# A change to a kernel

A Trainium2 kernel in Tile for eight cores. Each change is traced through the code before it is run; then its result is given, and at the end why.

## The inputs

From the reference program:

~~~python
kernel_name = 'mk_seq_postln_d1_jaxref_r4_d4c86f'
_drawn_inputs = setup_float32
def setup_float32(seed: int=0):
    np.random.seed(seed)
    _w = jnp.asarray
    def _L0_attn_setup():
        import jax, jax.numpy as jnp
        import numpy as np
        B, T, D = (2, 512, 1024)
        H = 32
        HKV = 1
        HD = D // H
        key = jax.random.key(0)
        ks = jax.random.split(key, 9)
        s = lambda fan_in: 1.0 / np.sqrt(fan_in)
        return {'x': jax.random.normal(ks[0], (B, T, D), dtype=jnp.float32), 'wq_w': jax.random.normal(ks[1], (H * HD, D), dtype=jnp.float32) * s(D), 'wq_b': jax.random.normal(ks[2], (H * HD,), dtype=jnp.float32) * 0.02, 'wk_w': jax.random.normal(ks[3], (HKV * HD, D), dtype=jnp.float32) * s(D), 'wk_b': jax.random.normal(ks[4], (HKV * HD,), dtype=jnp.float32) * 0.02, 'wv_w': jax.random.normal(ks[5], (HKV * HD, D), dtype=jnp.float32) * s(D), 'wv_b': jax.random.normal(ks[6], (HKV * HD,), dtype=jnp.float32) * 0.02, 'wo_w': jax.random.normal(ks[7], (D, H * HD), dtype=jnp.float32) * s(H * HD), 'wo_b': jax.random.normal(ks[8], (D,), dtype=jnp.float32) * 0.02}
    _L0_attn_in = _L0_attn_setup()
    def _L0_ffn_setup():
        import jax, jax.numpy as jnp
        import numpy as np
        FP8_MAX = 448.0
        EPS = 1e-12
        key = jax.random.key(0)
        kx, kw = jax.random.split(key)
        x = jax.random.normal(kx, (8, 512, 1024), dtype=jnp.float32)
        weight = jax.random.normal(kw, (1024, 1024), dtype=jnp.float32) * 0.02
        return {'x': x, 'weight': weight}
    _L0_ffn_in = _L0_ffn_setup()
    _d = {'L0_attn_x': _L0_attn_in['x'], 'L0_attn_wq_w': _L0_attn_in['wq_w'], 'L0_attn_wq_b': _L0_attn_in['wq_b'], 'L0_attn_wk_w': _L0_attn_in['wk_w'], 'L0_attn_wk_b': _L0_attn_in['wk_b'], 'L0_attn_wv_w': _L0_attn_in['wv_w'], 'L0_attn_wv_b': _L0_attn_in['wv_b'], 'L0_attn_wo_w': _L0_attn_in['wo_w'], 'L0_attn_wo_b': _L0_attn_in['wo_b'], 'L0_ffn_weight': _L0_ffn_in['weight']}
    _x0 = _d['L0_attn_x']
    _d['L0_attn_x'] = jax.random.normal(jax.random.fold_in(jax.random.key(0), 1), (2, 2048, 1024), dtype=_x0.dtype)
    del _x0
    return _d
def setup_float32(seed=0):
    import zlib
    import numpy as np
    out = dict(_drawn_inputs(seed))
    spreads = {}
    factors = {'L0_attn_wq_b': 31.818, 'L0_attn_wk_b': 64.0, 'L0_attn_wo_b': 3.015}
    for name, (base, spread) in spreads.items():
        noise = np.random.default_rng([zlib.crc32(name.encode()), seed]).standard_normal(out[name].shape)
        drawn = base * np.exp(spread * noise) if base else spread * noise
        out[name] = jnp.asarray(drawn.astype(out[name].dtype))
    for name, factor in factors.items():
        out[name] = (out[name] * factor).astype(out[name].dtype)
    return out
def setup_inputs():
    return {k: jnp.asarray(v).astype(jnp.bfloat16) for k, v in setup_float32(0).items()}
~~~

## The kernel

This version passes the check below.

~~~python
from concourse import bass, mybir
from concourse.libnrt import PhysicalAddress, get_dma_mask_from_physical
from concourse.replica_groups import logical_to_physical_core_id
BF = mybir.dt.bfloat16
F32 = mybir.dt.float32
ACTF = mybir.ActivationFunctionType
ALU = mybir.AluOpType
ENG = mybir.EngineType
AX = mybir.AxisListType
D, H, HD, NT = 1024, 32, 32, 512
EPS = 1e-5
PE_NS = 1 / 1.95
TILES = [3, 1, 0, 2]
ALL8 = [list(range(8))]
def input_shard_spec():
    eight = ("core_a", "core_b", "hbm")
    return {"L0_attn_x": ("core_a", None, None),
            "L0_attn_wo_w": (None, eight)}
def kernel(tc, ins, outs):
    nc = tc.nc
    PSUM = bass.MemoryType.PSUM
    with tc.tile_pool(name="const", bufs=1) as cp, \
         tc.tile_pool(name="pt", bufs=5) as ptp, \
         tc.tile_pool(name="work", bufs=2) as wp, \
         tc.tile_pool(name="ps_s", bufs=2, space=PSUM) as ps_s, \
         tc.tile_pool(name="ps_a", bufs=1, space=PSUM) as ps_a, \
         tc.tile_pool(name="ps_m", bufs=1, space=PSUM) as ps_m, \
         tc.manual_schedule(engines={ENG.PE, ENG.Activation, ENG.DVE, ENG.Pool, ENG.SP}):
        body(tc, nc, ins, outs[0], cp, ptp, wp, ps_s, ps_a, ps_m)
def body(tc, nc, ins, out, cp, ptp, wp, ps_s, ps_a, ps_m):
    startup = tc.tile_pool(name="startup", bufs=1)
    sp = startup.__enter__()
    x = ins["L0_attn_x"]
    wq, bq = ins["L0_attn_wq_w"], ins["L0_attn_wq_b"]
    wk, bk = ins["L0_attn_wk_w"], ins["L0_attn_wk_b"]
    wv, bv = ins["L0_attn_wv_w"], ins["L0_attn_wv_b"]
    wo, bo = ins["L0_attn_wo_w"], ins["L0_attn_wo_b"]
    wf = ins["L0_ffn_weight"]
    def after(dma, dep, why):
        tc.add_manual_dep(dma.ins, dep.ins.name,
                          mybir.DependencyInfo(mybir.DependencyClass.Sync, mybir.DependencyReason.DATA), reason=why)
    pid_s = nc.sync.partition_id()
    c_s = nc.sync.snap(pid_s % 4)
    wkvn = sp.tile([64, D], BF, name="wkvn")
    nc.scalar.dma_start(out=wkvn[0:32, :], in_=wk[:, :])
    nc.scalar.dma_start(out=wkvn[32:64, :], in_=wv[:, :])
    xr = x[0].rearrange("(j c) d -> c j d", c=4)
    xnat = sp.tile([128, 4, D], BF, name="xnat")
    for a in range(4):
        nc.sync.dma_start(out=xnat[:, a, :],
                          in_=xr[bass.ds(c_s, 1), a * 128:(a + 1) * 128, :].rearrange("o j d -> (o j) d"))
    wqn = sp.tile([128, 3, D], BF, name="wqn")
    nc.sync.dma_start(out=wqn[:, 0:2, :], in_=wq[0:256, :].rearrange("(h p) d -> p h d", p=128))
    nc.sync.dma_start(out=wqn[:, 2, :], in_=wq[bass.ds(pid_s * 128, 128), :])
    bnat = sp.tile([32, 128], BF, name="bnat")
    ident = cp.tile([128, 128], BF, name="ident")
    ones = cp.tile([128, 512], BF, name="ones")
    nc.vector.memset(ones[:], 1.0)
    nc.vector.memset(ident[:], 1.0)
    nc.vector.memset(bnat[:], 0.0)
    row = lambda b: b[:].rearrange("(o p) -> o p", o=1)
    nc.scalar.dma_start(out=bnat[16:17, 0:32], in_=row(bk))
    nc.scalar.dma_start(out=bnat[16:17, 32:64], in_=row(bv))
    nc.scalar.dma_start(out=bnat[0:8, :], in_=bq[:].rearrange("(h p) -> h p", p=128))
    nc.scalar.dma_start(out=bnat[8:16, :], in_=bo[:].rearrange("(h p) -> h p", p=128))
    nc.scalar.preload_act_table_set("natural_log_exp_and_others")
    nc.gpsimd.affine_select(out=ident[:], in_=ident[:], pattern=[[-1, 128]], compare_op=ALU.is_equal,
                            fill=0.0, base=0, channel_multiplier=1)
    m4 = sp.tile([32, 4, 128], BF, name="m4")
    nc.vector.memset(m4[:], 1.0)
    nc.gpsimd.affine_select(out=m4[:].rearrange("j c (e i) -> j c e i", e=4),
                            in_=m4[:].rearrange("j c (e i) -> j c e i", e=4),
                            pattern=[[1, 4], [-1, 4], [-4, 32]], compare_op=ALU.is_ge,
                            fill=0.0, base=0, channel_multiplier=4)
    pd = [cp.tile([128, 4, 4, 4, 128], BF, name=f"pd{i}") for i in range(2)]
    def zero_pd(eng, i):
        for e in range(1, 4):
            eng.memset(pd[i][:, e, :, :, 0:32 * e], 0.0)
    zero_pd(nc.gpsimd, 0)
    pid_v = nc.vector.partition_id()
    c_v = nc.vector.snap(pid_v % 4)
    b_v = nc.vector.snap(pid_v // 4)
    msel = sp.tile([32, 128], BF, name="msel")
    nc.vector.tensor_copy(msel[:], m4[:, bass.ds(c_v, 1), :].rearrange("j o p -> j (o p)"))
    warm = ps_s.tile([128, 512], F32, name="warm", tag="s")
    def warmup(n):
        for i in range(n):
            nc.tensor.matmul(warm[:], ones[:, 0:128], ones[:], start=True, stop=True)
    warmup(8)
    wkvT = sp.tile([128, 8, 64], BF, name="wkvT")
    biasT = cp.tile([128, 32], F32, name="biasT")
    mask = cp.tile([128, 32], BF, name="mask")
    pt = ps_a.tile([128, 8, 64], BF, name="tpa", tag="a")
    for d in range(8):
        nc.tensor.transpose(pt[:, d, :], wkvn[:, d * 128:(d + 1) * 128], ident[0:64, 0:64])
    nc.vector.tensor_copy(wkvT[:], pt[:])
    warmup(4)
    xT = sp.tile([128, 8, NT], BF, name="xT")
    kvl = sp.tile([64, NT], BF, name="kvl")
    pkv = ps_m.tile([64, 512], F32, name="pkv", tag="m")
    tps = []
    def kv_mm(a):
        cs = slice(a * 128, (a + 1) * 128)
        for d in range(8):
            nc.tensor.matmul(pkv[:, cs], wkvT[:, d, :], xT[:, d, cs], start=(d == 0), stop=(d == 7))
    tp1 = ps_s.tile([128, 3, 8, 128], BF, name="tp", tag="s")
    tp2 = None
    for a in range(4):
        if a == 3:
            tp2 = ps_s.tile([128, 3, 8, 128], BF, name="tp2", tag="s")
        pt = tp1[:, a, :, :] if a < 3 else tp2[:, 0, :, :]
        for d in range(8):
            nc.tensor.transpose(pt[:, d, :], xnat[:, a, d * 128:(d + 1) * 128], ident[:])
        cs = slice(a * 128, (a + 1) * 128)
        nc.vector.tensor_copy(xT[:, 0:5, cs], pt[:, 0:5, :])
        nc.scalar.copy(xT[:, 5:8, cs], pt[:, 5:8, :])
        if a:
            kv_mm(a - 1)
        else:
            warmup(4)
        if a == 3:
            pt = ps_a.tile([128, 64], BF, name="tpb", tag="a")
            nc.tensor.transpose(pt[:, 0:32], bnat[:], ident[0:32, 0:32])
            nc.tensor.transpose(pt[:, 32:64], msel[:], ident[0:32, 0:32])
            nc.vector.tensor_copy(biasT[:], pt[:, 0:32])
            nc.vector.tensor_copy(mask[:], pt[:, 32:64])
    kv_mm(3)
    kv_evac = nc.vector.tensor_scalar(kvl[:], pkv[:], biasT[0:64, 16:17], None, op0=ALU.add)
    wqTl = sp.tile([128, 3, 8, 128], BF, name="wqTl")
    tq = [ps_a.tile([128, 8, 128], BF, name="tpq", tag="a")[:], tp2[:, 1, :, :], tp2[:, 2, :, :]]
    for k in (0, 2, 1):
        for d in range(8):
            nc.tensor.transpose(tq[k][:, d, :], wqn[:, k, d * 128:(d + 1) * 128], ident[:])
        (nc.scalar.copy if k == 1 else nc.vector.tensor_copy)(wqTl[:, k, :, :], tq[k])
    wqT = sp.tile([128, 8, 8, 128], BF, name="wqT")
    kva = sp.tile([64, 8, NT], BF, name="kva")
    with tc.collective(replica_groups=ALL8, shared_outs=[wqT[:], kva[:]], sems=2) as cc:
        s0, s1 = cc.sems
        i0 = cc.remote_dma_broadcast_einops(kva[:], kvl[:], remote_sem=s0, repeat="R p f -> S p R f")
        i1 = cc.remote_dma_broadcast_einops(wqT[:].rearrange("p r d h -> p r (d h)"),
                                            wqTl[:, 2, :, :].rearrange("p d h -> p (d h)"),
                                            remote_sem=s1, repeat="R p f -> S p R f")
        cc.wait_inc(s0, i0, acquire=[kva[:]])
        cc.wait_inc(s1, i1, acquire=[wqT[:]])
    qT = cp.tile([128, 8, NT], BF, name="qT")
    xbT = cp.tile([128, 8, NT], BF, name="xbT")
    kT = cp.tile([128, 16, 4, 32], BF, name="kT")
    vT = sp.tile([32, 16, 4, 32], BF, name="vT")
    vv = cp.tile([128, 16, 33], BF, name="vv")
    nc.vector.memset(vv[:, :, 32:33], 1.0)
    def pieces(mms, per, hold):
        out_, cur, cols, first = [], [], 0, True
        for i, (c, f) in enumerate(mms):
            cur.append(f)
            cols += c
            if cols >= per or i == len(mms) - 1:
                lastp = i == len(mms) - 1
                out_.append((cols * PE_NS, first, hold if lastp else 0, (lambda fs=cur: [f() for f in fs])))
                cur, cols, first = [], 0, False
        return out_
    def run(items):
        for it in items:
            it[3]()
    tail = [None]
    def mtile(shape, dtype, name):
        if tail[0] is None:
            return ps_m.tile(shape, dtype, name=name, tag="m")
        tail[0] += 1
        return (ps_m, ps_s, ps_s)[tail[0] % 3].tile(shape, dtype, name=name, tag="mss"[tail[0] % 3])
    def wq_l(h, d):
        return wqTl[:, h, d, :] if h < 2 else wqT[:, h, d, :]
    def qa_items(h0, nh, alt=False):
        st = {}
        cs = slice(TILES[0] * 128, TILES[0] * 128 + 128)
        def mm(k, d):
            if k == 0 and d == 0:
                st["pq"] = ps_a.tile([128, nh, 128], F32, name="pq", tag="a") if alt else mtile([128, nh, 128], F32, "pq")
            nc.tensor.matmul(st["pq"][:, k, :], wq_l(h0 + k, d), xT[:, d, cs], start=(d == 0), stop=(d == 7))
            if k == nh - 1 and d == 7:
                nc.vector.tensor_tensor(qT[:, h0:h0 + nh, cs], st["pq"][:],
                                        biasT[:, h0:h0 + nh].unsqueeze(2).to_broadcast([128, nh, 128]), op=ALU.add)
        return pieces([(128, lambda k=k, d=d: mm(k, d)) for k in range(nh) for d in range(8)], 512, 600)
    def qb_items(h):
        st = {}
        lo, hi = (0, 384) if TILES[0] == 3 else (128, 512)
        def mm(d):
            if d == 0:
                st["pq"] = mtile([128, 384], F32, "pq")
            nc.tensor.matmul(st["pq"][:], wq_l(h, d), xT[:, d, lo:hi], start=(d == 0), stop=(d == 7))
            if d == 7:
                nc.vector.tensor_scalar(qT[:, h, lo:hi], st["pq"][:], biasT[:, h:h + 1], None, op0=ALU.add)
        return pieces([(384, lambda d=d: mm(d)) for d in range(8)], 384, 600)
    woT = cp.tile([128, 8, D], BF, name="woT")
    def wo_items():
        st = {}
        def tr(d):
            if d == 0:
                st["p"] = mtile([128, 8, 128], BF, "tpo")
            nc.tensor.transpose(st["p"][:, d, :], won[:, d, :], ident[:])
            if d == 7:
                woS = sp.tile([128, D], BF, name="woS")
                woC = sp.tile([128, D], BF, name="woC")
                sm = sp.tile([128, 2], F32, name="wsum")
                nc.vector.tensor_copy(woS[:], st["p"][:].rearrange("p d h -> p (d h)"))
                nc.vector.reduce_sum(sm[:, 0:1], woS[:], axis=AX.X)
                nc.vector.tensor_scalar(sm[:, 1:2], sm[:, 0:1], 1.0 / D, None, op0=ALU.mult)
                nc.vector.tensor_scalar(woC[:], woS[:], sm[:, 1:2], None, op0=ALU.subtract)
                with tc.collective(replica_groups=ALL8, shared_outs=[woT[:]], sems=1) as cc:
                    (recv,) = cc.sems
                    inc = cc.remote_dma_broadcast_einops(woT[:], woC[:], remote_sem=recv, repeat="R p f -> S p R f")
                    cc.wait_inc(recv, inc, acquire=[woT[:]])
        return pieces([(128, lambda d=d: tr(d)) for d in range(8)], 512, 900)
    def xmean_pre(eng=None):
        for o in range(8):
            nc.gpsimd.tensor_scalar(xbT[:, o, :], xT[:, o, :], biasT[:, 8 + o:9 + o], None, op0=ALU.add)
        xs = sp.tile([128, NT], F32, name="xs")
        nc.gpsimd.tensor_tensor(xs[:], xbT[:, 0, :], xbT[:, 1, :], op=ALU.add)
        for o in range(2, 8):
            nc.gpsimd.tensor_tensor(xs[:], xs[:], xbT[:, o, :], op=ALU.add)
        xs16 = sp.tile([128, 2, NT], BF, name="xs16")
        nc.gpsimd.tensor_copy(xs16[:, 0, :], xs[:])
        nc.gpsimd.tensor_tensor(xs16[:, 1, :], xs[:], xs16[:, 0, :], op=ALU.subtract)
        return xs16
    def xmean_items():
        def f():
            p = mtile([128, 512], F32, "pk")
            for k in range(2):
                nc.tensor.matmul(p[:], ones[:, 0:128], xs16[:, k, :], start=(k == 0), stop=(k == 1))
            xm = sp.tile([128, NT], BF, name="xm")
            nc.vector.tensor_scalar(xm[:], p[:], 1.0 / D, None, op0=ALU.mult)
            for o in range(8):
                nc.gpsimd.tensor_tensor(xbT[:, o, :], xbT[:, o, :], xm[:], op=ALU.subtract)
        return [(525.0, True, 900, f)]
    delayed = []
    now = [0]
    def delay(n, f):
        delayed.append((now[0] + n, f))
    def post_items(t, A):
        last = t == TILES[-1]
        qs = slice(t * 128, (t + 1) * 128)
        st = {}
        hsplit = 6 if last else 8
        def tr(h):
            if h == 0:
                st["AT"] = wp.tile([128, 8, 128], BF, name="AT", tag="AT")
            if h in (0, hsplit):
                st["h0"] = h
                st["p"] = mtile([128, 8, 128], BF, "tpt")
            nc.tensor.transpose(st["p"][:, h - st["h0"], :], A[:, h * 128:(h + 1) * 128], ident[:])
            if h in (hsplit - 1, 7):
                nc.vector.tensor_copy(st["AT"][:, st["h0"]:h + 1, :], st["p"][:, 0:h + 1 - st["h0"], :])
        def wom(ob, k, h, h0, h1):
            o = ob * 4 + k
            if k == 0 and h == h0:
                st["p"] = mtile([128, 4, 128], F32, "pk")
                if ob == 0 and h1 == 8:
                    st["hT"] = wp.tile([128, 8, 128], BF, name="hT", tag="hT")
                    st["hs"] = wp.tile([128, 8, 128], BF, name="hs", tag="hs")
            nc.tensor.matmul(st["p"][:, k, :], woT[:, h, o * 128:(o + 1) * 128], st["AT"][:, h, :],
                             start=(h == h0), stop=(h == h1 - 1))
            if k == 3 and h == h1 - 1:
                os = slice(ob * 4, ob * 4 + 4)
                if h1 < 8:
                    if ob == 0:
                        st["hP"] = cp.tile([128, 8, 128], F32, name="hP")
                    nc.vector.tensor_tensor(st["hP"][:, os, :], st["p"][:], xbT[:, os, qs], op=ALU.add)
                    return
                hT, hs = st["hT"], st["hs"]
                nc.vector.tensor_tensor(hT[:, os, :], st["p"][:], st["hP"][:, os, :] if last else xbT[:, os, qs],
                                        op=ALU.add)
                if last:
                    nc.scalar.activation(hs[:, os, :], hT[:, os, :], ACTF.Square)
                else:
                    nc.gpsimd.tensor_tensor(hs[:, os, :], hT[:, os, :], hT[:, os, :], op=ALU.mult)
        def half(n, i):
            hT = st["hT"]
            if i == 0:
                st["p%d" % n] = mtile([128, 512], F32, "pk")
                if n == 0:
                    if not last:
                        st["u"] = wp.tile([128, D], F32, name="u", tag="u")
                    st["bs"] = wp.tile([128, 2, 6], F32, name="bs", tag="bs")
                    st["s"] = wp.tile([128, 8], F32, name="sm", tag="sm")
            p = st["p%d" % n]
            if i < 8:
                nc.tensor.matmul(p[:], hT[:, i, :], wfn[:, i, n * 512:(n + 1) * 512],
                                 start=(i == 0), stop=False, skip_group_check=True)
            else:
                d = i - 8
                nc.tensor.matmul(p[:, d * 128:(d + 1) * 128], hT[:, 4 * n + d, :], ident[:],
                                 start=False, stop=(d == 3), skip_group_check=True)
            if i == 11:
                if last:
                    nc.vector.bn_stats(st["bs"][:, n, :], p[:])
                else:
                    us = st["u"][:, n * 512:(n + 1) * 512]
                    nc.vector.tensor_copy(us, p[:])
                    nc.vector.bn_stats(st["bs"][:, n, :], us)
        def stats():
            ps = mtile([128, 1], F32, "pst")
            for d in range(8):
                nc.tensor.matmul(ps[:], st["hs"][:, d, :], ones[:, 0:1], start=(d == 0), stop=(d == 7))
            nc.vector.tensor_scalar(st["s"][:, 0:1], ps[:], 1.0 / D, EPS, op0=ALU.mult, op1=ALU.add)
        def fin():
            s = st["s"]
            mv = wp.tile([128, 2], F32, name="mv", tag="mv")
            nc.vector.bn_aggr(mv[:], st["bs"][:])
            nc.vector.scalar_tensor_tensor(s[:, 1:2], s[:, 0:1], EPS, mv[:, 1:2], op0=ALU.mult, op1=ALU.add)
            def act():
                nc.scalar.activation(s[:, 2:3], s[:, 1:2], ACTF.Ln)
                nc.scalar.activation(s[:, 3:4], s[:, 2:3], ACTF.Exp, scale=-0.5)
                y = wp.tile([128, D], BF, name="y", tag="y")
                if last:
                    nc.vector.scalar_tensor_tensor(s[:, 4:5], mv[:, 0:1], -1.0, s[:, 3:4], op0=ALU.mult, op1=ALU.mult)
                    nc.vector.tensor_scalar(y[:, 0:512], st["p0"][:], mv[:, 0:1], s[:, 3:4],
                                            op0=ALU.subtract, op1=ALU.mult)
                    nc.scalar.activation(y[:, 512:1024], st["p1"][:], ACTF.Identity, bias=s[:, 4:5], scale=s[:, 3:4])
                    send(y, t * 128, 2)
                else:
                    nc.vector.tensor_scalar(y[:], st["u"][:], mv[:, 0:1], s[:, 3:4], op0=ALU.subtract, op1=ALU.mult)
                    send(y, t * 128, 1)
            delay(0 if last else 2, act)
        trs = lambda h0, h1: pieces([(128, lambda h=h: tr(h)) for h in range(h0, h1)], 512, 600)
        wos = lambda ob, h0, h1: pieces([(128, lambda k=k, h=h: wom(ob, k, h, h0, h1)) for k in range(4)
                                         for h in range(h0, h1)], 512, 700)
        ffn = lambda n: pieces([(512 if i < 8 else 128, lambda i=i: half(n, i)) for i in range(12)], 512, 1300)
        if last:
            early = trs(0, 6) + wos(0, 0, 6) + wos(1, 0, 6)
            order = [(0, 0, 4), (1, 0, 4), (0, 4, 12), (1, 4, 12)]
            ff = [(0.0, False, 0, lambda n=n, a=a, b=b: [half(n, i) for i in range(a, b)]) for n, a, b in order]
            return early, trs(6, 8) + wos(0, 6, 8) + wos(1, 6, 8) + ff + [(0.0, False, 0, stats), (0.0, False, 0, fin)]
        return [], (trs(0, 8) + wos(0, 0, 8) + wos(1, 0, 8) + ffn(0) + [(8 * 25.0, True, 400, stats)] + ffn(1)
                    + [(0.0, False, 0, fin)])
    sender = {}
    def open_sends():
        late = sender["pool"] = tc.tile_pool(name="late", bufs=1)
        lp = late.__enter__()
        land = []
        for i, t in enumerate(TILES):
            if i < 2:
                land.append(nc.dram_tensor(f"land{i}", [8, 128, D], BF)[:].rearrange("r p d -> p r d"))
            else:
                land.append(lp.tile([128, 8, D], BF, name=f"ya{i}")[:])
        sender["land"] = land
        sender["cm"] = tc.collective(replica_groups=ALL8, shared_outs=land, sems=len(TILES) + 1)
        sender["cc"] = sender["cm"].__enter__()
        sender["n"] = 0
        sender["sem"] = 0
    def close_sends():
        sender["cm"].__exit__(None, None, None)
        sender["pool"].__exit__(None, None, None)
    def send(y, j0, parts):
        if not sender:
            startup.__exit__(None, None, None)
            open_sends()
        cc, i = sender["cc"], sender["n"]
        sender["n"] += 1
        w = D // parts
        land = [(sender["land"][i][:, :, k * w:(k + 1) * w], y[:, k * w:(k + 1) * w]) for k in range(parts)]
        sems = [cc.sems[sender["sem"] + k] for k in range(parts)]
        sender["sem"] += parts
        for arm in tc.SwitchCoreId([ENG.Pool]):
            rank = arm.logical % 8
            phys = [logical_to_physical_core_id(arm.logical - rank + r, arm.node_id_4, trn_type="TRN2")
                    for r in range(8)]
            masks = [get_dma_mask_from_physical(phys[r], phys[0]) for r in range(8)]
            if rank:
                to = PhysicalAddress.from_phys(phys[0], node_id=arm.node_id_4)
                for (ya, yy), recv in zip(land, sems):
                    cc.remote_dma(ya[:, rank, :], yy, remote_sem=recv, pid=to.pnc, routing_id=to.rid,
                                  dma_engine_mask=masks[rank])
            else:
                if i == 0:
                    cc.wait_entry_barrier(synchronizes=[land[0][0]])
                for (ya, _), recv in zip(land, sems):
                    cc.wait_inc(recv, sum(bin(m).count("1") for m in masks[1:]), acquire=[ya])
        with tc.If(pid_s == 0):
            o = [out[b].rearrange("(j c) d -> j c d", c=4)[j0:j0 + 128, :, :] for b in range(2)]
            for k, (ya, yy) in enumerate(land):
                nc.sync.dma_start(out=o[0][:, 0:1, k * w:(k + 1) * w], in_=yy.unsqueeze(1))
            for k, (ya, yy) in enumerate(land):
                nc.sync.dma_start(out=o[0][:, 1:4, k * w:(k + 1) * w], in_=ya[:, 1:4, :])
                nc.sync.dma_start(out=o[1][:, :, k * w:(k + 1) * w], in_=ya[:, 4:8, :])
    def spread(dst, p0, n0, n1):
        src = kva[p0:p0 + 32, bass.ds(b_v * 4, 4), n0 * 32:n1 * 32].rearrange("p e (n i) -> p n e i", i=32)
        return nc.vector.tensor_copy(dst[:, n0:n1, :, :], src)
    spreads = [spread(kT[32 * g:32 * g + 32], 0, 0, 2) for g in range(4)]
    first_spread = spreads[0]
    run(qa_items(0, 2))
    for g in range(4):
        spread(kT[32 * g:32 * g + 32], 0, 2, 16)
    spread(vT[:], 32, 0, 16)
    wfn = cp.tile([128, 8, D], BF, name="wfn")
    won = sp.tile([128, 8, 128], BF, name="won")
    dma = nc.sync.dma_start(out=won[:], in_=wo[:, :].rearrange("(k p) c -> p k c", p=128))
    after(dma, first_spread, "let the exchanges go first")
    for i in range(4):
        nc.sync.dma_start(out=wfn[:, 2 * i:2 * i + 2, :],
                          in_=wf[256 * i:256 * (i + 1), :].rearrange("(k p) n -> p k n", p=128))
    zero_pd(nc.gpsimd, 1)
    xs16 = xmean_pre()
    units = []
    avgroups = []
    def full_units(t, o):
        ids = []
        for m in range(2 * t):
            ids.append([])
            for g in range(4):
                ids[-1].append(len(units))
                units.append(dict(kind=("f",), t=t, g=g, w=512, hg=2 * o + 1,
                                  mm=[(2 * m + k, 2 * o, 2, t * 128, 128, k * 256) for k in range(2)]))
        return ids
    pdn = [0]
    def diag_units(t, pr):
        buf = pdn[0] % 2
        pdn[0] += 1
        ids = {}
        for e, parts in ((0, ((0, 0),)), (1, ((1, 0),)), (2, ((2, 0), (3, 256)))):
            for g in range(4):
                for ee, _ in parts:
                    ids.setdefault(ee, []).append(len(units))
                units.append(dict(kind=("d", e, buf, pr, t), t=t, g=g, w=[512, 384, 384][e], hg=4 * pr + 3,
                                  parts=parts,
                                  mm=[(4 * t + ee, 4 * pr, 4, t * 128 + 32 * ee, 128 - 32 * ee, off)
                                      for ee, off in parts]))
        return buf, ids
    for t in TILES:
        for pr in range(2):
            o = 2 * pr
            f0 = full_units(t, o)
            buf, dg = diag_units(t, pr)
            f1 = full_units(t, o + 1)
            for oo, fu in ((o, f0), (o + 1, f1)):
                seq = []
                df = [("d", e, buf, dg[e]) for e in range(4)]
                ff = [("f", m, fu[m]) for m in range(2 * t)]
                seq = ff + df if oo == o else df + ff
                for i, q in enumerate(seq):
                    avgroups.append(dict(t=t, o=oo, q=q, first=i == 0, last=i == len(seq) - 1,
                                         need=max(q[-1])))
    triples = [list(range(i, min(i + 3, len(units)))) for i in range(0, len(units), 3)]
    def emit_s(tr):
        s = ps_s.tile([128, 3, 512], F32, name="s", tag="s")
        for k in range(2):
            for si, ui in enumerate(tr):
                U = units[ui]
                if k < len(U["mm"]):
                    kb, h0, nh, q0, w, off = U["mm"][k]
                    g = U["g"]
                    nc.tensor.matmul(s[:, si, off:off + nh * w], kT[32 * g:32 * g + 32, kb, :, :].rearrange("p c i -> p (c i)"),
                                     qT[32 * g:32 * g + 32, h0:h0 + nh, q0:q0 + w], start=True, stop=True)
        return s
    SC = float(HD) ** -0.5
    masks = []
    def emit_exp(tr, s):
        p = None
        ns = 0.0
        i = 0
        while i < len(tr):
            U = units[tr[i]]
            j = i
            while j < len(tr) and units[tr[j]]["kind"] == U["kind"]:
                j += 1
            if U["kind"][0] == "f":
                if p is None:
                    p = ptp.tile([128, 3, 512], BF, name="p", tag="p")
                nc.scalar.activation(p[:, i:j, :], s[:, i:j, :], ACTF.Exp, scale=SC)
                for a in range(i, j):
                    units[tr[a]]["loc"] = (p, a)
                ns += (j - i) * 512 / 1.2 + 51
            else:
                buf = U["kind"][2]
                g0 = U["g"]
                for ee, off in U["parts"]:
                    w = 128 - 32 * ee
                    dst = pd[buf][:, ee, g0:g0 + j - i, :, :]
                    nc.scalar.activation(dst[:, :, :, 32 * ee:128],
                                         s[:, i:j, off:off + 4 * w].rearrange("p n (h q) -> p n h q", h=4),
                                         ACTF.Exp, scale=SC)
                    dm = dst[:, :, :, 32 * ee:32 * ee + 32].rearrange("p n h q -> p (n h) q")
                    masks.append((dm, 4 * (j - i)))
                    ns += (j - i) * 4 * w / 1.2 + 51
            i = j
        return ns
    avt = {}
    At = {}
    posts = {}
    def emit_av(G):
        t, o = G["t"], G["o"]
        if G["first"]:
            avt[0] = ps_a.tile([128, 8, 33], F32, name="av", tag="a")
            if o == 0:
                At[t] = wp.tile([128, D], BF, name="A", tag="A")
        a = avt[0]
        q = G["q"]
        lst = []
        if q[0] == "f":
            for k in range(2):
                for g in range(4):
                    p, sl = units[q[2][g]]["loc"]
                    for hl in range(2):
                        lst.append((hl * 4 + g, 2 * q[1] + k, p[:, sl, (k * 2 + hl) * 128:(k * 2 + hl) * 128 + 128]))
        else:
            e, buf = q[1], q[2]
            for g in range(4):
                for hl in range(2):
                    lst.append((hl * 4 + g, 4 * t + e, pd[buf][:, e, g, (o % 2) * 2 + hl, :]))
        for i, (h, kb, lhs) in enumerate(lst):
            nc.tensor.matmul(a[:, h, :], lhs, vv[:, kb, :], start=G["first"] and i == 0, stop=G["last"],
                             skip_group_check=True)
        if G["last"]:
            rc = wp.tile([128, 8], F32, name="rc", tag="rc")
            nc.vector.reciprocal(rc[:], a[:, :, 32])
            nc.vector.tensor_tensor(At[t][:, o * 256:(o + 1) * 256].rearrange("p (h e) -> p h e", e=32), a[:, :, 0:32],
                                    rc[:].unsqueeze(2).to_broadcast([128, 8, 32]), op=ALU.mult)
            if o == 2:
                posts[t] = post_items(t, At[t])
                fill.extend(posts[t][0])
            if o == 3:
                fill.extend(posts[t][1])
        return len(lst) * 25.0
    fill = []
    qdone = {TILES[0]: 1}
    def qmark(t, h):
        def f():
            qdone[t] = h
        return (0.0, False, 0, f)
    fill.extend(qa_items(2, 2) + [qmark(TILES[0], 3)] + qa_items(4, 4) + [qmark(TILES[0], 7)])
    fill.extend(wo_items())
    for h in range(8):
        fill.extend(qb_items(h) + [qmark(-1, h)])
        if h == 2:
            fill.extend(xmean_items())
    clk = dict(pe=0.0, dve=0.0, misc=0.0, av=0.0)
    def on_dve(ready, cost):
        clk["dve"] = max(clk["dve"], ready) + cost
        return clk["dve"]
    def do_fill(it):
        c, need, hold, f = it
        if need:
            clk["pe"] = max(clk["pe"], clk["misc"])
        f()
        clk["pe"] += c
        if hold:
            clk["misc"] = on_dve(clk["pe"] + 250, min(hold, 650)) + 100
            clk["dve"] += max(0, hold - 650)
    def need_q(tr):
        for u in tr:
            t, h = units[u]["t"], units[u]["hg"]
            while qdone.get(t if t == TILES[0] else -1, -1) < h:
                do_fill(fill.pop(0))
    N = len(triples)
    stiles = {0: emit_s(triples[0]), 1: emit_s(triples[1])}
    pv = ps_m.tile([128, 16, 32], BF, name="pv", tag="m")
    for n in range(16):
        nc.tensor.transpose(pv[:, n, :], vT[:, n, :, :].rearrange("p c i -> p (c i)"), ident[0:32, 0:32])
    nc.vector.tensor_copy(vv[:, :, 0:32], pv[:])
    act_end = 500.0
    sready = {0: 0.0, 1: 400.0}
    clk["pe"] = 1800.0
    avq = list(avgroups)
    tof = {}
    pready = {}
    def av_start(G):
        if any(u not in pready for u in G["q"][-1]):
            return None
        r = max(pready[u] for u in G["q"][-1])
        return max(r, clk["av"]) if G["first"] else r
    def do_av():
        G = avq.pop(0)
        clk["pe"] = max(clk["pe"], av_start(G))
        clk["pe"] += emit_av(G)
        if G["last"]:
            clk["av"] = on_dve(clk["pe"] + 250, 500) + 100
    for t in range(N):
        now[0] = t
        tr = triples[t]
        for u in tr:
            tof[u] = t
        if any(units[u]["kind"][0] == "f" for u in tr):
            while len({tof[u] for G in avq if G["q"][0] == "f" for u in G["q"][-1] if u in tof and tof[u] != t}) >= 5:
                do_av()
        act_end = max(act_end, sready[t] + 230) + emit_exp(tr, stiles.pop(t))
        for f in [f for k, f in delayed if k <= t]:
            f()
        delayed[:] = [(k, f) for k, f in delayed if k > t]
        limit = act_end + 750
        while True:
            G = avq[0] if avq else None
            st = av_start(G) if G else None
            late = st is not None and min(G["q"][-1]) <= (triples[t - 2][-1] if t >= 2 else -1)
            can_av = st is not None and st <= clk["pe"] + 60 and clk["pe"] + 400 <= limit
            can_fill = bool(fill) and not (fill[0][1] and clk["misc"] > clk["pe"] + 60) and clk["pe"] + fill[0][0] <= limit
            if can_av and (late or not can_fill):
                do_av()
            elif can_fill:
                do_fill(fill.pop(0))
            else:
                nxt = [v for v in (st, clk["misc"] if fill else None) if v is not None and clk["pe"] < v < act_end - 300]
                if not nxt:
                    break
                clk["pe"] = min(nxt)
        done = act_end + 200
        for dm, n in masks:
            nc.vector.tensor_tensor(dm, dm, mask[:].unsqueeze(1).to_broadcast([128, n, 32]), op=ALU.mult)
            done = on_dve(act_end + 150, 70 + n * 17) + 100
        masks.clear()
        for u in tr:
            pready[u] = done
        if t + 2 < N:
            need_q(triples[t + 2])
            clk["pe"] = max(clk["pe"], act_end + 150) + 108
            stiles[t + 2] = emit_s(triples[t + 2])
            clk["pe"] += 263
            sready[t + 2] = clk["pe"]
            clk["pe"] += 108
    while avq:
        emit_av(avq.pop(0))
    tail[0] = 0
    while fill or delayed:
        if fill:
            fill.pop(0)[3]()
        now[0] += 1
        for f in [f for k, f in delayed if k <= now[0]]:
            f()
        delayed[:] = [(k, f) for k, f in delayed if k > now[0]]
    close_sends()
~~~

## The check

Each version is built for the chip and then run in the instruction-level simulator with its race detector on. The run must end, and the outputs must be finite and agree with the reference within bounds. A version can fail by a data race, a semaphore race, a deadlock, NaN or inf, wrong values, a read of memory that it has not written, or a refusal by the build. The simulator fills memory that was never written with NaN and refuses most reads of bytes that still belong to an earlier tile. Tile gives a tile its slot at its first write; tiles of one tag take their slots in the order in which the code first writes them, while other ready work may be reordered; a deadlock over slots is found when the kernel is built.

## Change 1, to the kernel above

~~~diff
--- before.py
+++ after.py
@@ -12,6 +12,8 @@
 PE_NS = 1 / 1.95
 TILES = [3, 1, 0, 2]
 ALL8 = [list(range(8))]
+NEG = -1e30
+SAFE_SCORE = 0.0
 def input_shard_spec():
     eight = ("core_a", "core_b", "hbm")
     return {"L0_attn_x": ("core_a", None, None),
@@ -54,7 +56,12 @@
     nc.sync.dma_start(out=wqn[:, 2, :], in_=wq[bass.ds(pid_s * 128, 128), :])
     bnat = sp.tile([32, 128], BF, name="bnat")
     ident = cp.tile([128, 128], BF, name="ident")
-    ones = cp.tile([128, 512], BF, name="ones")
+    hsel = cp.tile([128, 4], BF, name="hsel")
+    nrm = cp.tile([128, 16], F32, name="nrm")
+    nc.vector.memset(hsel[:], 0.0)
+    for g in range(4):
+        nc.vector.memset(hsel[32 * g:32 * g + 32, g:g + 1], 1.0)
+    ones = cp.tile([128, 128], BF, name="ones")
     nc.vector.memset(ones[:], 1.0)
     nc.vector.memset(ident[:], 1.0)
     nc.vector.memset(bnat[:], 0.0)
@@ -85,7 +92,8 @@
     warm = ps_s.tile([128, 512], F32, name="warm", tag="s")
     def warmup(n):
         for i in range(n):
-            nc.tensor.matmul(warm[:], ones[:, 0:128], ones[:], start=True, stop=True)
+            for k in range(4):
+                nc.tensor.matmul(warm[:, k * 128:(k + 1) * 128], ones[:], ones[:], start=True, stop=True)
     warmup(8)
     wkvT = sp.tile([128, 8, 64], BF, name="wkvT")
     biasT = cp.tile([128, 32], F32, name="biasT")
@@ -262,7 +270,7 @@
                 os = slice(ob * 4, ob * 4 + 4)
                 if h1 < 8:
                     if ob == 0:
-                        st["hP"] = cp.tile([128, 8, 128], F32, name="hP")
+                        st["hP"] = sender["lp"].tile([128, 8, 128], F32, name="hP")
                     nc.vector.tensor_tensor(st["hP"][:, os, :], st["p"][:], xbT[:, os, qs], op=ALU.add)
                     return
                 hT, hs = st["hT"], st["hs"]
@@ -334,7 +342,7 @@
     sender = {}
     def open_sends():
         late = sender["pool"] = tc.tile_pool(name="late", bufs=1)
-        lp = late.__enter__()
+        lp = sender["lp"] = late.__enter__()
         land = []
         for i, t in enumerate(TILES):
             if i < 2:
@@ -509,28 +517,147 @@
             nc.tensor.matmul(a[:, h, :], lhs, vv[:, kb, :], start=G["first"] and i == 0, stop=G["last"],
                              skip_group_check=True)
         if G["last"]:
-            rc = wp.tile([128, 8], F32, name="rc", tag="rc")
-            nc.vector.reciprocal(rc[:], a[:, :, 32])
-            nc.vector.tensor_tensor(At[t][:, o * 256:(o + 1) * 256].rearrange("p (h e) -> p h e", e=32), a[:, :, 0:32],
-                                    rc[:].unsqueeze(2).to_broadcast([128, 8, 32]), op=ALU.mult)
+            evac_av(t, o, a)
+            last = t == TILES[-1]
             if o == 2:
                 posts[t] = post_items(t, At[t])
-                fill.extend(posts[t][0])
+                if last:
+                    guard(t, (0, 1, 2))
+                    fill.extend(posts[t][0])
             if o == 3:
+                guard(t, (3,) if last else (0, 1, 2, 3))
                 fill.extend(posts[t][1])
         return len(lst) * 25.0
+    def evac_av(t, o, a):
+        rc = wp.tile([128, 8], F32, name="rc", tag="rc")
+        nc.vector.reciprocal(rc[:], a[:, :, 32])
+        nc.vector.tensor_tensor(At[t][:, o * 256:(o + 1) * 256].rearrange("p (h e) -> p h e", e=32), a[:, :, 0:32],
+                                rc[:].unsqueeze(2).to_broadcast([128, 8, 32]), op=ALU.mult)
+    def norm_items(c, src, n):
+        st = {}
+        def sq():
+            st["s"] = wp.tile([128, 512], BF, name="sq", tag="sq")
+            nc.gpsimd.tensor_tensor(st["s"][:, 0:n], src, src, op=ALU.mult)
+        def mm():
+            p = mtile([128, n // 32], F32, "nps")
+            for i in range(n // 128):
+                nc.tensor.matmul(p[:, 4 * i:4 * i + 4], st["s"][:, i * 128:(i + 1) * 128], hsel[:],
+                                 start=True, stop=True)
+            nc.vector.reduce_max(nrm[:, c:c + 1], p[:], axis=AX.X)
+        return (0.0, False, 0, sq), (n // 128 * 25.0, True, 150, mm)
+    flags = {}
+    def flag_items(key, lo, hi):
+        def f():
+            r = wp.tile([128, 2], F32, name="nr", tag="nr")
+            rb = wp.tile([128, 2], BF, name="nrb", tag="nrb")
+            nc.vector.reduce_max(r[:, 0:1], nrm[:, 0:4], axis=AX.X)
+            nc.vector.reduce_max(r[:, 1:2], nrm[:, lo:hi], axis=AX.X)
+            nc.vector.tensor_scalar(rb[:], r[:], 1.03, None, op0=ALU.mult)
+            p = mtile([1, 2, 128], F32, "nps")
+            for i in range(2):
+                nc.tensor.matmul(p[:, i, :], rb[:, i:i + 1], ident[:], start=True, stop=True)
+            m = wp.tile([1, 4], F32, name="nm", tag="nm")
+            fl = cp.tile([1, 1], mybir.dt.int32, name="flag" + key)
+            nc.vector.reduce_max(m[:, 0:2], p[:], axis=AX.X)
+            nc.vector.tensor_tensor(m[:, 2:3], m[:, 0:1], m[:, 1:2], op=ALU.mult)
+            nc.vector.tensor_scalar(m[:, 3:4], m[:, 2:3], SAFE_SCORE * SAFE_SCORE * HD, None, op0=ALU.is_gt)
+            nc.vector.tensor_copy(fl[:], m[:, 3:4])
+            flags[key] = fl
+        return [(300.0, True, 500, f)]
+    regs = {}
+    def guard(t, octets):
+        key = "a" if t == TILES[0] else "b"
+        if key not in regs:
+            while key not in flags:
+                do_fill(fill.pop(0))
+            regs[key] = nc.values_load(flags[key][0:1, 0:1], engines=(ENG.PE, ENG.Activation, ENG.DVE),
+                                       min_val=0, max_val=1)
+        with tc.If(regs[key] == 1):
+            exact(t, octets)
+    def exact(t, octets):
+        qs = slice(t * 128, (t + 1) * 128)
+        mn = wp.tile([128, 4, 128], BF, name="mn", tag="mn", bufs=1)
+        nc.vector.memset(mn[:], 0.0)
+        for e in range(4):
+            if e:
+                nc.vector.memset(mn[:, e, 0:32 * e], NEG)
+            nc.vector.tensor_scalar(mn[:, e, 32 * e:32 * e + 32], mask[:], -1.0, -NEG, op0=ALU.add, op1=ALU.mult)
+        mx = wp.tile([128, 4, 32], F32, name="mx", tag="mx", bufs=1)
+        nc.vector.memset(mx[:], 0.0)
+        for h in range(8 * octets[0], 8 * octets[-1] + 8):
+            g = slice(32 * (h % 4), 32 * (h % 4) + 32)
+            for ch in range(t + 1):
+                p = ps_m.tile([128, 4, 128], F32, name="xs", tag="m")
+                nc.tensor.matmul(p[:], qT[g, h // 4, qs], kT[g, 4 * ch:4 * ch + 4, :, :].rearrange("p n c i -> p n (c i)"),
+                                 start=True, stop=ch < t, skip_group_check=True)
+                if ch == t:
+                    for e in range(4):
+                        nc.tensor.matmul(p[:, e, :], mn[:, e, :], ident[:], start=False, stop=e == 3,
+                                         skip_group_check=True)
+                nc.vector.reduce_max(mx[:, ch, h:h + 1], p[:].rearrange("p e k -> p (e k)"), axis=AX.X)
+        for ch in range(1, t + 1):
+            nc.vector.tensor_tensor(mx[:, 0, :], mx[:, 0, :], mx[:, ch, :], op=ALU.max)
+        negm = wp.tile([128, 32], BF, name="negm", tag="negm", bufs=1)
+        mT = wp.tile([128, 128], BF, name="mT", tag="mT", bufs=1)
+        nc.vector.tensor_scalar(negm[:], mx[:, 0, :], -1.0, None, op0=ALU.mult)
+        nc.vector.memset(mT[:], 0.0)
+        p = ps_m.tile([32, 128], BF, name="xm", tag="m")
+        nc.tensor.transpose(p[:], negm[:], ident[:])
+        nc.vector.tensor_copy(mT[0:32, :], p[:])
+        for o in octets:
+            a = ps_a.tile([128, 8, 33], F32, name="xa", tag="a")
+            for m in range(2 * t + 2):
+                for g in range(4):
+                    p = ps_m.tile([128, 2, 2, 128], F32, name="xp", tag="m")
+                    for k in range(2):
+                        nc.tensor.matmul(p[:, k, :, :], kT[32 * g:32 * g + 32, 2 * m + k, :, :].rearrange("p c i -> p (c i)"),
+                                         qT[32 * g:32 * g + 32, 2 * o:2 * o + 2, qs], start=k == 0, stop=False,
+                                         skip_group_check=True)
+                    for k in range(2):
+                        for hl in range(2):
+                            h = (2 * o + hl) * 4 + g
+                            nc.tensor.matmul(p[:, k, hl, :], ident[:, h:h + 1].to_broadcast([128, 128]), mT[:],
+                                             start=False, stop=False, skip_group_check=True)
+                            e = 2 * m + k - 4 * t
+                            if e >= 0:
+                                nc.tensor.matmul(p[:, k, hl, :], ident[:], mn[:, e, :], start=False, stop=False,
+                                                 skip_group_check=True)
+                    px = wp.tile([128, 4, 128], BF, name="px", tag="px")
+                    nc.scalar.activation(px[:], p[:].rearrange("p k h q -> p (k h) q"), ACTF.Exp, scale=SC)
+                    for k in range(2):
+                        for hl in range(2):
+                            nc.tensor.matmul(a[:, hl * 4 + g, :], px[:, 2 * k + hl, :], vv[:, 2 * m + k, :],
+                                             start=m == 0 and g == 0 and k == 0 and hl == 0, stop=m == 2 * t + 1,
+                                             skip_group_check=True)
+            evac_av(t, o, a)
     fill = []
     qdone = {TILES[0]: 1}
     def qmark(t, h):
         def f():
             qdone[t] = h
         return (0.0, False, 0, f)
+    t0 = slice(TILES[0] * 128, TILES[0] * 128 + 128)
+    kn = [norm_items(c, kT[:, 4 * c:4 * c + 4, :, :].rearrange("p n c i -> p (n c i)"), 512) for c in range(4)]
+    qn = [norm_items(4 + c, qT[:, 4 * c:4 * c + 4, t0], 512) for c in range(2)]
+    lo = 0 if TILES[0] == 3 else 128
+    rn = [norm_items(6 + h, qT[:, h, lo:lo + 384], 384) for h in range(8)]
     fill.extend(qa_items(2, 2) + [qmark(TILES[0], 3)] + qa_items(4, 4) + [qmark(TILES[0], 7)])
+    fill.extend([kn[0][0], kn[1][0]])
     fill.extend(wo_items())
+    fill.extend([kn[0][1], kn[1][1], kn[2][0], kn[3][0]])
     for h in range(8):
         fill.extend(qb_items(h) + [qmark(-1, h)])
+        if h == 0:
+            fill.extend([kn[2][1], kn[3][1], qn[0][0], qn[1][0]])
+        if h == 1:
+            fill.extend([qn[0][1], qn[1][1]] + flag_items("a", 4, 6))
         if h == 2:
             fill.extend(xmean_items())
+        fill.append(rn[h][0])
+        if h:
+            fill.append(rn[h - 1][1])
+    fill.append(rn[7][1])
+    fill.extend(flag_items("b", 6, 14))
     clk = dict(pe=0.0, dve=0.0, misc=0.0, av=0.0)
     def on_dve(ready, cost):
         clk["dve"] = max(clk["dve"], ready) + cost
~~~

### Trace

1. Hunks in order.
 - Constants `NEG`, `SAFE_SCORE = 0.0`.
 - `hsel` [128,4] and `nrm` [128,16] added to const; `ones` shrinks from 512 to 128 columns.
 - `warmup` writes four 128-column pieces of `warm`.
 - `hP` moves from `cp` to the `late` pool through `sender["lp"]`.
 - `emit_av` calls `evac_av` and `guard`.
 - New `norm_items` and `flag_items`: tag "sq" (2 bufs), `mtile` PSUM, flag tiles.
 - New `guard` and `exact`: a `tc.If` on PE, Activation and DVE, with PSUM tiles in `ps_m` tag "m" (1 buf) and `ps_a` tag "a" (1 buf).
 - `fill` gains the norm and flag items.

2. Does any reader still need columns 128..511 of `ones`? The readers are `ones[:, 0:128]` in `xmean_items`, `ones[:, 0:1]` in `stats` and the rewritten warmup. All are inside 128. Closed.

3. Is `sender["lp"]` set before `hP` is created? `hP` is made in the early items of tile 2, queued after o==2 of tile 2. The first `send` follows tile 3's `fin`, delayed two triples. `fill` is FIFO and tile 3's posts stand ahead of tile 2's, with tiles 1 and 0 between. `open_sends` runs first. Moving 4096 bytes out of const, and 768 bytes saved on `ones`, offset the new small work tiles.

4. Norm items. `hsel` is zeroed and then set on partitions 32g..32g+31, starts 0, 32, 64, 96. A matmul with `st["s"]` as stationary gives [128,4] per block; for n=512 `p` is [128,16], each slice a complete `start=True, stop=True` group. By the Trainium skill's PSUM page a `first_mm` clears bits, not data, so earlier slices survive. `reduce_max` writes fp32. Columns 0..3 come from kn, 4..5 from qn, 6..13 from rn, and each flag reads only written columns.

5. Can the "sq" ring lock up? First writes go kn0, kn1, kn2, kn3, qn0, qn1, rn0, and so on. The write of rn0 stands before `qn[0][1]` in `fill`, so Pool holds rn0 until qn0's matmul on PE. PE meanwhile runs `qb_items(1)`, which needs `ps_m` and DVE but nothing from Pool after rn0. PE reaches qn0's matmul and the slot frees. For rn1 the slot of qn1 was read earlier; for rn2 that of rn0 was read at h=1. No cycle here.

6. The flag. `rb[:, i:i+1]` against `ident` gives [1,128] in `p[:, i, :]`; the max lands in `m[:, 0:2]`, the product in `m[:, 2:3]`. The threshold is 0·0·32 = 0, so the product of positive norms is above it and the flag is 1. The exact path therefore always runs. It recomputes softmax with a subtracted max, so its result is meant to be right; it is no stub.

7. Exact arithmetic. `mn[key, e, q]` is zero or -1e30, matching pd's zero columns 0..32e and `mask`. For t=3, ch runs 0..3 over 512 keys each and the mask is added at ch=3. `mT[0:32]` holds minus max per head; `ident[:, h:h+1].to_broadcast` spreads row h over the keys. The h-to-column mapping `hl*4+g` agrees with `emit_av`. `evac_av` rewrites `At[t]` before the posts read it. All operands are on PE, ACT or DVE, so the three engines with the loaded register cover the block. No value fault is found.

8. Slots in `exact`. `p = ps_m.tile([128, 4, 128], F32, name="xs", tag="m")` wants the single slot of `ps_m`. Who may hold it when `guard` is called? Until the tail, `mtile` returns `ps_m.tile(..., tag="m")`, so every fill item of several pieces holds that slot from its first piece to its evacuation after the last. `guard` is called from `emit_av`, and `do_av` runs between any two pieces: the inner loop chooses `do_av` or `do_fill` one piece at a time. The `need` flag gates only the first piece of an item; nothing makes `do_av` wait until an open item is finished. `guard` drains `fill` only `while key not in flags`, which does nothing once the flag item has run.

9. Is an item half done at some guard? A wos item is 32 matmuls of 128 columns, so 8 pieces on one "pk" tile; ffn is 9 pieces on one tile (eight of 512, then four 128s); trs is 2. A tile's posts come to about 9.7 us of PE. Only about six boundaries in some 29 pieces leave the slot free, though the hold after an evacuation lengthens the stay there.

10. Tile by tile.
 - Tile 3 has 120 units (40 triples, about 53 us of exp). S takes about 19 us and AV about 13 us, so the initial fill, about 17 us, may be finished or nearly so. Its guard may be clean.
 - Tile 1 has 56 units: about 25 us, less 9 for S and 6.4 for AV, leaving about 9.5 us against tile 3's 9.7 us. Borderline.
 - Tile 0 has 24 units, 8 triples, about 9 us of exp, less 3.9 for S and 3.2 for AV, leaving about 2 us against tile 1's 9.7 us. Its guard most likely falls inside wos or ffn of tile 1.
 - Tile 2's guard after o==2 comes about three quarters through, with tile 0's posts likely still queued; the one after o==3 again finds queued pieces. Guards reached in `while avq: emit_av(avq.pop(0))` also run before `tail[0] = 0`, with whatever item was open.

 A clean boundary at all five is unlikely, though the model clock cannot be followed exactly by hand.

11. Follow tile 0's guard with a wos item open after, say, 3 of 8 pieces. "pk" was first written, so it owns the `ps_m` slot. Its release depends on all accessors: the five remaining pieces on PE and the DVE add. Those are written after the `tc.If`. PE and DVE are in `manual_schedule(engines={ENG.PE, ...})`, so the code order holds, and the If block is a discrete unit with no outside instruction interleaved. The block's first `xs` matmul needs pk's slot; pk's last pieces stand behind the block on PE. That is a cycle, and it is found at build time whatever the flag's value.

12. Could `ps_a` do the same? `xa` (tag "a") follows `av`, whose last readers, the reciprocal and multiply, come before the block. That closes.

13. Another doubt: in `xs` and `xp`, K=32 matmuls of row group g and K=128 matmuls go to one bank. The PSUM page warns of different row tiles; whether a full-array matmul after a 32-row tile counts is not said. It stays possible, but comes only in a run after a successful build.

14. Weighing: arithmetic, flag and norm rings hold together. The one fault found is the single `ps_m` slot taken by a half-issued fill item while `exact` needs it, nearly unavoidable over five guards and met at the build. The forecast is a slot deadlock; a pass would need every guard to land on an item boundary.

Verdict before the run: it deadlocks (chance of passing: 14 in 100).

### Result

The version deadlocked.

~~~text
concourse.bass_interp.DeadlockException: Deadlock detected!
Tile xs_1603 (needed by I-1591, BassTileConditionalBlock from kernel.py::575) is waiting for a slot of tag 'm' of pool 'ps_m' (bufs=1); all of that tag's slots are held by pq_1545.
If the tiles on a line above must be live at the same time, raise bufs= for their tag or give some of them another tag.
Core 0, ins I-3933, InstMatmult from kernel.py::197 deadlocked waiting for instruction I-1591, BassTileConditionalBlock from kernel.py::575 to start in instruction I-3933
Core 0, ins I-3934, InstMatmult from kernel.py::197 deadlocked waiting for instruction I-3933, InstMatmult from kernel.py::197 to start in instruction I-3934
Core 0, ins I-3936, InstMatmult from kernel.py::458 deadlocked waiting for instruction I-3934, InstMatmult from kernel.py::197 to start in instruction I-3936
Core 0, ins I-3937, InstMatmult from kernel.py::458 deadlocked waiting for instruction I-3936, InstMatmult from kernel.py::458 to start in instruction I-3937
Core 0, ins I-3938, InstMatmult from kernel.py::458 deadlocked waiting for instruction I-3937, InstMatmult from kernel.py::458 to start in instruction I-3938
Core 0, ins I-3940, InstMatmult from kernel.py::458 deadlocked waiting for instruction I-3936, InstMatmult from /op
~~~

## Trying a fix

Steps 8 and 11 found it. `xs_1603` is the first PSUM tile of the `tc.If` at 575; `pq_1545` belongs to a `qb_items` matmul group (197) opened before tile 3's guard, whose matmuls I-3933 and I-3934 wait for block I-1591. The guard must first finish the open item.

~~~diff
--- before.py
+++ after.py
@@ -256,4 +256,6 @@
                 st["p"] = mtile([128, 8, 128], BF, "tpt")
             nc.tensor.transpose(st["p"][:, h - st["h0"], :], A[:, h * 128:(h + 1) * 128], ident[:])
+            if h == 7:
+                tdone.add(t)
             if h in (hsplit - 1, 7):
                 nc.vector.tensor_copy(st["AT"][:, st["h0"]:h + 1, :], st["p"][:, 0:h + 1 - st["h0"], :])
@@ -494,4 +496,5 @@
     At = {}
     posts = {}
+    tdone = set()
     def emit_av(G):
         t, o = G["t"], G["o"]
@@ -499,4 +502,7 @@
             avt[0] = ps_a.tile([128, 8, 33], F32, name="av", tag="a")
             if o == 0:
+                back = TILES.index(t) - 2
+                while back >= 0 and TILES[back] not in tdone:
+                    do_fill(fill.pop(0))
                 At[t] = wp.tile([128, D], BF, name="A", tag="A")
         a = avt[0]
@@ -573,4 +579,6 @@
             regs[key] = nc.values_load(flags[key][0:1, 0:1], engines=(ENG.PE, ENG.Activation, ENG.DVE),
                                        min_val=0, max_val=1)
+        while fill and not fill[0][1]:
+            do_fill(fill.pop(0))
         with tc.If(regs[key] == 1):
             exact(t, octets)
~~~

Only an item's first piece carries the true flag, so the drain stops at a boundary with `ps_m` free once DVE has evacuated. The added norm items also push posts later; the second loop issues the transposes that free the two-slot tag "A" before its reuse. FIFO order is unchanged. What remains is what the deadlock hid: 32-row and full-row matmuls sharing a bank in `exact`, and its values. The slot cure looks certain, the rest probable. Chance of passing: 66 in 100.

The patched version passed the check.

The run confirms that the build's slot cycle is gone and that nothing it hid fails the check; the patched version was not run on a chip. The patch cures the fault. Draining the open item before the If puts its remaining pieces ahead of the block instead of after it, and the test also takes queued `qmark` and `sq` items where no slot is held. No run tested the `tdone` hunks alone, so their need is not proven.

## Why change 1 failed

The deciding rule comes from `manual_schedule`, which keeps the written order on PE and DVE, from an If being one discrete unit, and from `bufs=1` on `ps_m`. Where the written order is kept on an engine that the block uses, a slot that the block has yet to take must have its holder's last use on that engine written before the block. Before the change no block wanted a `ps_m` slot between two pieces: the fill items took it one after another, and attention used `ps_s` and `ps_a`.

On a chip. The build stops while the instructions are being ordered, so no program exists and nothing reaches a chip.

The trace in hindsight. Steps 8 and 11 decided it: the single `ps_m` slot, held by a half-issued item across the If.

Step 11 followed tile 0's guard and a `wos` item; the run stopped earlier, at tile 3's guard with `pq` open. Step 10 had only guessed that this guard "may be clean".

Two counts are false. Step 9's "some 29 pieces" is 38: 2 + 16 + 18 + 1 + 1. Step 10's "initial fill, about 17 us" omits the added norm and flag items; 31744 columns, 525 ns and 1800 ns give about 18.6 us. Step 3's offset also falls short: `sq`, `px`, `mn`, `mx`, `mT` and `negm` take 5952 bytes a partition against the 4864 moved or saved, though the patched version, with the same tiles, fits.

Step 13's row-tile doubt is unsettled: the patched version keeps those matmuls, and its simulator pass says nothing of the chip. Step 12's `ps_a` is not named by the message.

To carry over. When a conditional block that takes a pool slot is inserted into manually scheduled code, check at each insertion point whether any slot of that tag that the block needs is held by a tile whose last use is written after the block, such as the tile of a half-issued item.
